# A change to a kernel

A Trainium2 kernel in raw Bass. Each change is traced through the code before it is run; then its result is given, and at the end why.

## The inputs

From the reference program:

~~~python
kernel_name = 'mk_gnn_preln_d2_gnn_r16_5e939a'
~~~

The reference program's inputs, by name, type and shape:

~~~text
x: float32 [6250, 256]
src: int32 [106250]
dst: int32 [106250]
edge_type_8: int32 [106250]
L0_gnn_W_rel: float32 [3, 8, 256, 256]
L0_gnn_W_root: float32 [3, 256, 256]
L0_gnn_bias: float32 [3, 256]
L1_gnn_Wv: float32 [256, 256]
L1_gnn_bv: float32 [256]
L1_gnn_wq: float32 [256]
L1_gnn_bq: float32 []
L1_gnn_wk: float32 [256]
L1_gnn_bk: float32 []
~~~

## The kernel

This version passes the check below. Parts that the changes do not touch are left out, as marked.

~~~python
import numpy as np
import concourse.bass as bass
from concourse import mybir
from contextlib import ExitStack
F32 = mybir.dt.float32
I32 = mybir.dt.int32
ALU = mybir.AluOpType
ACT = mybir.ActivationFunctionType
AX = mybir.AxisListType
P = 128
EPS = 1e-5
SLOPE = 0.2
FAR = 1e30
LEAST_MAX = -1e29
def gnn_program(nc, x, src, dst, etype, w_rel, w_root, bias, wv, bv, wq, bq, wk, bk, out):
    N, D = x.shape
    E = src.shape[0]
    L, R = w_rel.shape[0], w_rel.shape[1]
    K = D // P
    NT = (N + P - 1) // P
    LAST = N - (NT - 1) * P
    PAIRS = NT // 2
    assert NT % 2 == 1 and D == K * P and R % 2 == 0
    USES = [PAIRS + 1, PAIRS]
    TROWS = NT * P * R
    HROW = D + 4
    TW = R * D
# ... lines 28 to 30 left out
    KEPT = -(-(RUN - N // P + 5) // 8) * 8
# ... lines 32 to 37 left out
    FIRST_BLOCKS = (KM + 1) // 2
    GROUP = 4
    CH = -(-NCH // (2 * GROUP)) * 2 * GROUP
    GROUPS = CH // GROUP
    RINGS = 10
    RING = GROUP * RINGS
    MEAN = -(-(E - N) * P // N)
    SLOTS = -(-(MEAN + P) // P) + 1
    HELD = SLOTS + 1
    PIECES = -(-HELD // GROUP)
    LAG = 8
    AT_ONCE = 7
    RELEASES = GROUPS - RINGS
    HALF = GROUPS // 2
    STEP = min(SLOTS, (CH - SLOTS) // NT)
# ... lines 53 to 55 left out
    PLAN = -(-(SLOTS + PIECES) // 8) * 8
    BATCH = 16
    PARTED = 1
    assert SLOTS <= CH and HELD + 2 * GROUP <= RING and HALF <= P and NCH == CH <= COLS and 0 < FAR_PAD
    assert PIECES == -(-SLOTS // GROUP)
    assert (SLOTS + GROUP - 2) // GROUP + 1 <= LAG < RINGS and PIECES >= 3
    assert 1 < KM and FIRST_BLOCKS * P <= 512
    PAD_DST = 1e6
    RINGS_PAST = CH // RING
    def slots_of(c, end=HELD):
        return range(GROUP * c, min(GROUP * (c + 1), end))
    def gathered(c):
        return slots_of(c, SLOTS)
    def uses(g):
        return -(-(GROUPS - g) // RINGS)
    tables = [nc.dram_tensor(f"table{l}", (TROWS, D), F32, kind="Internal").ap() for l in range(L)]
    tables_by_node = [t.rearrange("(n r) d -> n (r d)", r=R) for t in tables]
# ... lines 73 to 79 left out
    with ctx:
        def sb(name, shape, dt=F32):
            return ctx.enter_context(nc.sbuf_tensor(name, shape, dt))
        def sem(name):
            return ctx.enter_context(nc.semaphore(name))
# ... lines 85 to 87 left out
        root = sb("root", [P, NT, D])
# ... lines 89 to 91 left out
        stage = sb("stage", [P, 2, TW])
# ... lines 93 to 95 left out
        back = sb("back", [P, 2, TW])
        loops = sb("loops", [P, NT, R])
# ... lines 98 to 105 left out
        xT = sb("xT", [P, 2, K, P])
        first_T = sb("first_T", [P, 2, K, P])
# ... lines 108 to 113 stand in the diff
        key = sb("key", [P, NT + 1])
# ... lines 115 to 122 left out
        credit = sb("credit", [1, 96])
# ... lines 124 to 127 left out
        denom = sb("denom", [P, 3])
        ident = sb("ident", [P, P])
        ones = sb("ones", [P, P])
# ... lines 131 to 135 left out
        need = sb("need", [1, GROUPS], I32)
# ... lines 137 to 140 left out
        weights = wide[:, 0:K * (R + 1) * D].rearrange("p (k w) -> p k w", k=K)
# ... lines 142 to 146 left out
        def past_attn(cols):
            part = stage_row[:, own[0]:own[0] + cols]
# ... lines 149 to 151 left out
        h_row = past_attn(2 * HROW).rearrange("p (b d) -> p b d", b=2)
# ... lines 153 to 158 stand in the diff
        def room(rows, cols, dt=F32):
            part = ring[0:rows, at[0]:at[0] + cols]
            at[0] += cols
            return part if dt == F32 else part.bitcast(dt)
# ... lines 163 to 172 left out
        passed = room(1, NT * RINGS_PAST).rearrange("p (t j) -> p t j", j=RINGS_PAST)
        rounds, slot_number, wraps = room(1, NT), room(1, SLOTS), room(1, NT * SLOTS)
# ... lines 175 to 182 stand in the diff
        desk = masks[:, :, :, :].rearrange("p b s n -> p (b s n)")
        is_loop, step_up, counts_f, loop_rest = (desk[:, RUN * k:RUN * (k + 1)] for k in (0, 1, 2, 4))
        words, moved = (desk[:, RUN * k:RUN * (k + 1)].bitcast(I32) for k in (2, 1))
# ... lines 186 to 197 stand in the diff
        coded, run_step, closed, runs_kept, chunks_loaded = (
            sem("coded"), sem("run_step"), sem("closed"), sem("runs_kept"), sem("chunks_loaded"))
# ... lines 200 to 206 stand in the diff
        ranges_ready, below_ready, counted = sem("ranges_ready"), sem("below_ready"), sem("counted")
# ... lines 208 to 212 left out
        plan_marked, plan_reduced, need_reduced = sem("plan_marked"), sem("plan_reduced"), sem("need_reduced")
# ... lines 214 to 225 left out
        xT_ready = sems("xT_ready", 2)
        transformed = sems("transformed", 2)
        evacuated = sems("evacuated", NB)
        stored = sems("stored", 2)
        features_stored, features_loaded = sems("features_stored", 2), sems("features_loaded", 2)
        landed = sems("landed", RINGS)
        in_order = sem("in_order")
        added = sem("added")
# ... lines 234 to 243 stand in the diff
        others_ready = sems("others_ready", 2)
# ... lines 245 to 253 left out
        attn_ready = sems("attn_ready", PIECES)
# ... lines 255 to 259 left out
        far_mask, far_aggregated, far_done = sem("far_mask"), sem("far_aggregated"), sem("far_done")
        f_listed, f_landed, f_localised = sem("f_listed"), sem("f_landed"), sem("f_localised")
        f_mask, f_masked, f_turned, f_scored, f_done = (
            sem("f_mask"), sem("f_masked"), sem("f_turned"), sem("f_scored"), sem("f_done"))
        f_top, f_neg, f_exp, f_inverse = sem("f_top"), sem("f_neg"), sem("f_exp"), sem("f_inverse")
        f_back, f_attn, f_aggregated = sem("f_back"), sem("f_attn"), sem("f_aggregated")
        f_scaled = sem("f_scaled")
        def settle(eng, *values):
            for value in values:
                if not isinstance(value, int):
                    eng.lower_val(value)
# ... lines 271 to 278 stand in the diff
        code_i = desk[:, RUN * 3:RUN * 4].bitcast(I32)
# ... lines 280 to 293 stand in the diff
                skip_runtime_bounds_check_because="ring offsets and group counts, clamped where they are computed")
            return values[0:SLOTS], [groups & AT_MOST_GROUPS for groups in values[SLOTS:SLOTS + PIECES]]
# ... lines 296 to 312 left out
        full_n = [HALF, 2, NT]
# ... lines 314 to 340 left out
        def _(pool):
# ... lines 342 to 349 left out
            def step(instruction):
                steps[0] += 1
                instruction.then_inc(prep_step, 1)
                pool.wait_ge(prep_step, steps[0])
# ... lines 354 to 374 left out
            step(pool.iota(ring_starts, [[RING, RINGS_PAST]], base=RING, channel_multiplier=0,
                           allow_small_or_imprecise_dtypes=True))
            step(pool.iota(slot_number, [[1, SLOTS]], base=0, channel_multiplier=0,
                           allow_small_or_imprecise_dtypes=True))
            step(pool.iota(piece_end, [[GROUP, PIECES]], base=2 * GROUP - 1, channel_multiplier=0,
                           allow_small_or_imprecise_dtypes=True))
# ... lines 381 to 387 stand in the diff
                rest = E - first - RUNS * RUN
                pool.dma_start(to[0:RUNS, :], of[first:first + RUNS * RUN].rearrange("(p e) -> p e", e=RUN)
                               ).then_inc(edges_loaded, 16)
                pool.dma_start(to[RUNS:RUNS + 1, 0:rest], of[first + RUNS * RUN:E].unsqueeze(0)).then_inc(edges_loaded, 16)
# ... lines 392 to 445 left out
            pool.tensor_scalar(passed, passed, 0.0, None, ALU.is_ge).then_inc(plan_marked, 1)
            by_piece = [1, NT, PIECES]
            step(pool.tensor_tensor(piece_ends, at_start.unsqueeze(2).to_broadcast(by_piece),
                                    piece_end.unsqueeze(1).to_broadcast(by_piece), ALU.add))
            pool.tensor_copy(piece_ends_i, piece_ends).then_inc(plan_marked, 1)
# ... lines 451 to 464 stand in the diff
                _, begins = nc.values_load_multi_w_load_instructions(
                    starts[0:1, first:end], engines=[pool.engine], min_val=0, max_val=CH - SLOTS,
                    skip_runtime_bounds_check_because="first chunks, clamped where they are computed")
# ... lines 468 to 544 left out
        def _(sp):
# ... lines 546 to 610 left out
            def relay(l):
                counts = []
                for n in range(GROUPS):
                    sp.wait_ge(landed[n % RINGS], 16 * GROUP * (l * uses(n % RINGS) + n // RINGS + 1))
                    sp.sem_inc(in_order, 1)
                    m = n - LAG
                    if 0 <= m < RELEASES:
# ... lines 618 to 632 stand in the diff
                    load_weights(l + 1)
                else:
                    for k in range(K):
                        sp.dma_start(wv_sb[:, k, :], wv[k * P:(k + 1) * P, :]).then_inc(params_loaded, 16)
                relay(l)
            relay(L)
            for b in range(2):
# ... lines 640 to 649 stand in the diff
            for k, counted_by_dma in enumerate(by_dma, len(by_one)):
                nc.vector.memset(credit[:, k:k + 1], 0.0).then_inc(counted_by_dma, 16 * CREDIT)
# ... lines 652 to 662 left out
            def normalise(of, use, b):
# ... lines 664 to 709 stand in the diff
# ... lines 710 to 715 left out
# ... lines 716 to 722 stand in the diff
                instruction.then_inc(run_step, 1)
                dve.wait_ge(run_step, ordered[0])
# ... lines 725 to 827 left out
            before_layers_at(tile_before_layers, (
                (SOME // 2 * 2, from_here_later), *((closing(k), step) for k, step in enumerate(closings)),
# ... lines 830 to 836 stand in the diff
# ... lines 837 to 839 left out
                nc.vector.tensor_scalar(tile_kinds[:, g % 2, at_pair, :], tile_base[:, 0:NT], loop_base[:, k:k + 1],
                                        loop_kind[:, k:k + 1], ALU.is_equal, ALU.mult).then_inc(node_masks_ready, 1)
# ... lines 842 to 863 left out
            def far_conv_block(number, k, i):
# ... lines 865 to 869 left out
                nc.vector.tensor_tensor(root[:, i, :], sum_ps[0][:, 0:D], root[:, i, :], ALU.add
                                        ).then_inc(far_done, 1)
                settle(dve, CREDIT + number + 1)
# ... lines 873 to 886 stand in the diff
                                        ).then_inc(z_ready[b], 1)
            def next_table(l, i, j, b):
                evacuate(l + 1, i, (l + 1) * USES[b] + j, b)
            for l in range(L - 1):
# ... lines 891 to 903 left out
                next_table(l, NT - 1, PAIRS, 0)
# ... lines 905 to 915 stand in the diff
                settle(dve, i + 1)
                dve.wait_ge(residual_ready, i + 1)
# ... lines 918 to 923 left out
            def to_attention(i, j, b):
                dve.wait_ge(h_ready[b], CREDIT + j + 1)
                dve.wait_ge(h_stored[b], 16 * CREDIT + 16 * j)
# ... lines 927 to 940 stand in the diff
# ... lines 941 to 1038 left out
            def denominator(i):
                dve.wait_ge(exp_ready, PIECES * (i + 1))
                nc.vector.tensor_reduce(denom[:, 0:1], chunk_sum[:, :], AX.X, ALU.add).then_inc(denom_step, 1)
                dve.wait_ge(denom_step, 3 * i + 1)
                nc.vector.tensor_scalar(denom[:, 1:2], denom[:, 0:1], far_sum[:, bass.ds(i, 1)], None, ALU.add
                                        ).then_inc(denom_step, 1)
# ... lines 1045 to 1053 stand in the diff
            MIDDLE = PIECES - 1
# ... lines 1055 to 1072 left out
        def _(act):
            def relu_turned(use, b, freed, count):
# ... lines 1075 to 1094 stand in the diff
                act.wait_ge(dst_turned, 1)
                first = FIRST_BLOCKS * P
                nc.scalar.copy(dst_T[:, 0:first], sum_ps[0][:, 0:first]).then_inc(dst_ready, 1)
                nc.scalar.copy(dst_T[:, first:COLS], sum_ps[1][:, 0:COLS - first]).then_inc(dst_ready, 1)
# ... lines 1099 to 1101 left out
            def keep_broken():
                act.wait_ge(broken_summed, 1)
                nc.scalar.copy(broken, sum_ps[1][:, 0:1]).then_inc(broken_copied, 1)
            act.wait_ge(consts_ready, CONSTS)
            deviation(0)
# ... lines 1107 to 1153 stand in the diff
                    load_features(i, b)
                if l == L - 1:
                    if not isinstance(i, int) or i > 1:
                        settle(act, i - 1)
                        act.wait_ge(residual_ready, i - 1)
                    load_x(i, b, last)
# ... lines 1160 to 1174 stand in the diff
                    act.wait_ge(far_done, CREDIT + (l + 1) * nb * NT)
                    act.wait_ge(consts_ready, CONSTS)
                if l in (0, L - 1):
                    for b in range(2):
                        act.wait_ge(stored[b], table_stored(l + 1, b, USES[b] * (l + 1)))
# ... lines 1180 to 1204 stand in the diff
# ... lines 1205 to 1265 left out
            def attend(i, b, last=False, store=None, build=True):
                settle(act, i + 1)
                act.wait_ge(neg_max_ready, i + 1)
                for c in range(PIECES + 2):
# ... lines 1270 to 1277 stand in the diff
                        if c == PIECES and build:
# ... lines 1279 to 1283 left out
                        store()
# ... lines 1285 to 1292 stand in the diff
                act.wait_ge(h_stored[b], 16 * CREDIT + 16 * USES[b])
# ... lines 1294 to 1307 left out
        def _(pe):
            pe.wait_ge(consts_ready, CONSTS)
            def turn(use, b):
                pe.wait_ge(z_ready[b], CREDIT + use + 1)
# ... lines 1312 to 1343 stand in the diff
                    last = nc.tensor.transpose(sum_ps[b][:, at_block * P:(at_block + 1) * P],
# ... lines 1345 to 1352 left out
            def sum_starts():
                pe.wait_ge(dst_ready, 2)
                pe.wait_ge(counted, 1)
                nc.tensor.matmul(sum_ps[0][:, 0:NT], ones[:, :], count, start=True, stop=True).then_inc(starts_summed, 1)
# ... lines 1357 to 1359 left out
                                 ).then_inc(broken_summed, 1)
# ... lines 1361 to 1367 stand in the diff
                    last = nc.tensor.matmul(bank[NB - 1][:, 0:NT], node_masks[:, g % 2, k, :], tile_kinds[:, g % 2, k, :],
# ... lines 1369 to 1386 left out
            def sum_tile(l, where, j, b, pieces=range(PIECES)):
                slots, groups = where
                use = l * USES[b] + j
                if l == 0 and pieces[0] == 0:
                    pe.wait_ge(features_loaded[b], 16 * (use + 1))
                    for k in range(K):
                        nc.tensor.matmul(sum_ps[b][:, 0:D], first_T[:, b, k, :], first_root[:, k, :],
# ... lines 1394 to 1416 stand in the diff
                for i in range(1, NT):
# ... lines 1418 to 1420 left out
                    upcoming = next_table(l, i - 1, (i - 1) // 2, 1 - b, i + 1 if i < NT - 1 else None)
# ... lines 1422 to 1490 left out
            def add_piece(where, i, b, c):
                settle(pe, CREDIT + i + 1)
                pe.wait_ge(attn_ready[c], CREDIT + i + 1)
                for s in slots_of(c):
# ... lines 1495 to 1501 stand in the diff
                settle(pe, CREDIT + j)
# ... lines 1503 to 1534 left out
~~~

## The check

Each version is built for the chip and then run in the instruction-level simulator with its race detector on. The run must end, and the outputs must be finite and agree with the reference within bounds. A version can fail by a data race, a semaphore race, a deadlock, NaN or inf, wrong values, a read of memory that it has not written, or a refusal by the build. The simulator fills memory that was never written with NaN and refuses most reads of bytes that still belong to an earlier tile.

## Change 1, to the kernel above

~~~diff
--- before.py
+++ after.py
@@ -108,6 +108,7 @@
         first_root = sb("first_root", [P, K, D])
         bias_row = sb("bias_row", [P, D])
         bv_row = sb("bv_row", [P, D])
+        loop_sum = sb("loop_sum", [P, D])
         wq_row = sb("wq_row", [P, D])
         wk_row = sb("wk_row", [P, D])
         bqk = sb("bqk", [P, 2])
@@ -153,6 +154,8 @@
         product, summed = past_attn(D), past_attn(D)
         assert own[0] <= 2 * TW
         own_rows = back[:, 0, 0:2 * HROW].rearrange("p (b d) -> p b d", b=2)
+        loaded_back = back[:, 0, :].rearrange("p (r d) -> p r d", r=R)
+        weighted = back[:, 1, :].rearrange("p (r d) -> p r d", r=R)
         def slot(s, width=HROW):
             return ring[:, s * HROW:s * HROW + width]
         at = [0]
@@ -175,8 +178,8 @@
         slot_at = room(1, NT * SLOTS)
         piece_end = room(1, PIECES)
         piece_ends, piece_ends_i = (room(1, NT * PIECES, of).rearrange("p (t c) -> p t c", c=PIECES) for of in (F32, I32))
-        limit, five = room(HALF, 2), room(HALF, NT)
-        past, need_sum, need_part = (room(HALF, 2 * NT).rearrange("p (j t) -> p j t", t=NT) for _ in range(3))
+        limit, tiles_to = room(HALF, 2), room(HALF, NT)
+        past, need_sum = (room(HALF, 2 * NT).rearrange("p (j t) -> p j t", t=NT) for _ in range(2))
         need_f = room(HALF, 2)
         need_i = room(HALF, 2, I32)
         assert at[0] <= RING * HROW
@@ -186,12 +189,12 @@
         assert 5 * RUN <= 2 * WIDTH
         CREDIT = 1
         CONSTS = 10
+        EARLY = 2
         sum_ps = [ctx.enter_context(nc.psum_tensor(f"sum_ps{b}", [P, 512], F32)) for b in range(2)]
         turn_ps = ctx.enter_context(nc.psum_tensor("turn_ps", [P, K, P], F32))
         NB = R // 2 + 1
         bank = [ctx.enter_context(nc.psum_tensor(f"bank{q}", [P, 512], F32)) for q in range(NB)]
         score_ps, attn_ps = bank[0:2], bank[2:4]
-        loop_ps = bank[0][:, 0:D]
         consts_ready = sem("consts_ready")
         prep_step = sem("prep_step")
         edges_loaded = sem("edges_loaded")
@@ -200,7 +203,8 @@
         far_kept = sem("far_kept")
         loops_listed, node_masks_ready, loops_added, loops_known = (
             sem("loops_listed"), sem("node_masks_ready"), sem("loops_added"), sem("loops_known"))
-        root_step, back_step = sem("root_step"), sem("back_step")
+        back_step = sem("back_step")
+        banks_copied, banks_read, rooted = sem("banks_copied"), sem("banks_read"), sem("rooted")
         back_loaded = sems("back_loaded", 2)
         own_loaded = sems("own_loaded", 2)
         runs_measured = sem("runs_measured")
@@ -234,10 +238,9 @@
         released = sem("released")
         mask_ready = sems("mask_ready", 2)
         mask_distance = sems("mask_distance", 2)
-        summed_ready, residual_ready = sem("summed_ready"), sem("residual_ready")
+        residual_ready = sem("residual_ready")
         h_ready = sems("h_ready", 2)
         h_biased = sems("h_biased", 2)
-        dot_ready = sem("dot_ready")
         qk_ready = sems("qk_ready", 2)
         h_stored = sems("h_stored", 2)
         code_shifted = sem("code_shifted")
@@ -271,8 +274,8 @@
             eng.wait_ge(consts_ready, CONSTS)
         def weights_of(l):
             return 16 * (K + 1) + 16 * (2 * K + 1) * l
-        def loops_done(tile, types):
-            return R * (tile + 1) + types
+        def transforms(use, b):
+            return CREDIT + NB * min(use, USES[b]) + 2 * max(use - USES[b], 0)
         EDGE_LOADS = 8
         FAR_STORES = 6
         CHUNK_LOADS = 2 * (bool(KEPT // P) + bool(KEPT % P))
@@ -280,14 +283,14 @@
         dst_kept = desk[:, 0:COLS]
         def columns(t, c):
             return t[:, GROUP * P * c:min(GROUP * P * (c + 1), WIDTH)]
-        def pieces_done(l, tile):
-            return CREDIT + (l * NT + tile + 1) * PIECES
+        def tile_added(l, tile):
+            return CREDIT + l * NT + tile + 1
         def bank_of_table(l, q):
             return tables_by_node[l][(NT - 1) * P:NT * P, 512 * q:512 * (q + 1)]
         def table_stored(l, b, uses):
-            return 16 * (CREDIT + uses + (l * (R // 2 - 1) if b == (NT - 1) % 2 else 0))
+            return 16 * (CREDIT + uses + (R // 2 - 1 + l - 1 if l and b == (NT - 1) % 2 else 0))
         AT_MOST_GROUPS = (1 << GROUPS.bit_length()) - 1
-        AT_MOST_PIECES = (1 << (NT * PIECES).bit_length()) - 1
+        AT_MOST_TILES = (1 << NT.bit_length()) - 1
         def load_plan(eng, i):
             _, values = nc.values_load_multi_w_load_instructions(
                 plan[0:1, bass.ds(i * PLAN, PLAN)], engines=[eng.engine], min_val=0, max_val=(RING - 1) * HROW,
@@ -381,7 +384,7 @@
             step(pool.memset(piece_end[:, PIECES - 1:PIECES], float(SLOTS - 1 + GROUP)))
             step(pool.iota(limit, [[GROUP, 2]], base=GROUP - 1, channel_multiplier=2 * GROUP,
                            allow_small_or_imprecise_dtypes=True))
-            step(pool.iota(five, [[PIECES, NT]], base=0, channel_multiplier=0, allow_small_or_imprecise_dtypes=True))
+            step(pool.iota(tiles_to, [[1, NT]], base=1, channel_multiplier=0, allow_small_or_imprecise_dtypes=True))
             pool.wait_ge(weights_loaded, weights_of(0))
             pool.wait_ge(x_some, 16)
             for to, of, first in ((dst_i, dst, 0), (next_i, dst, 1), (src_i, src, 0), (type_i, etype, 0)):
@@ -451,14 +454,8 @@
             step(pool.tensor_tensor(past, limit.unsqueeze(2).to_broadcast(full_n),
                                     first_f[0:HALF, :].unsqueeze(1).to_broadcast(full_n), ALU.subtract))
             step(pool.tensor_scalar(need_sum, past, 0.0, None, ALU.is_ge))
-            step(pool.tensor_tensor(need_part, need_sum, five.unsqueeze(1).to_broadcast(full_n), ALU.mult))
-            step(pool.tensor_tensor(need_sum, need_sum, need_part, ALU.add))
-            for k in range(1, PIECES):
-                step(pool.tensor_scalar(need_part, past, float(GROUP * k), None, ALU.is_ge))
-                if k < PIECES - 1:
-                    step(pool.tensor_tensor(need_sum, need_sum, need_part, ALU.add))
-                else:
-                    pool.tensor_tensor(need_sum, need_sum, need_part, ALU.add).then_inc(plan_marked, 1)
+            pool.tensor_tensor(need_sum, need_sum, tiles_to.unsqueeze(1).to_broadcast(full_n), ALU.mult
+                               ).then_inc(plan_marked, 1)
             pool.wait_ge(dst_ready, 2)
             for first in range(0, NT, AT_ONCE):
                 end = min(first + AT_ONCE, NT)
@@ -618,15 +615,17 @@
                         if m % BATCH == 0:
                             end = min(m + BATCH, GROUPS)
                             _, counts = nc.values_load_multi_w_load_instructions(
-                                need[0:1, m:end], engines=[sp.engine], min_val=1, max_val=NT * PIECES,
-                                skip_runtime_bounds_check_because="counts of pieces, largest over the tiles")
-                        value = (counts[m % BATCH] & AT_MOST_PIECES) + (CREDIT + l * NT * PIECES)
+                                need[0:1, m:end], engines=[sp.engine], min_val=1, max_val=NT,
+                                skip_runtime_bounds_check_because="counts of tiles")
+                        value = (counts[m % BATCH] & AT_MOST_TILES) + (CREDIT + l * NT)
                         settle(sp, value)
                         sp.wait_ge(added, value)
                         sp.sem_inc(released, 1)
             for l in range(L):
                 for q in range(NB):
-                    sp.wait_ge(evacuated[q], CREDIT + NT * (l + 1))
+                    sp.wait_ge(evacuated[q], CREDIT + NT)
+                for tiles_done in (banks_copied, banks_read, rooted):
+                    sp.wait_ge(tiles_done, CREDIT + NT * l)
                 for b in range(2):
                     sp.wait_ge(stored[b], table_stored(l + 1, b, USES[b] * (l + 1)))
                 if l < L - 1:
@@ -640,10 +639,8 @@
                 sp.wait_ge(out_stored[b], 16 * CREDIT + 16 * USES[b])
         @block.vector
         def _(dve):
-            for k, counted_by_type in enumerate((root_step, back_step)):
-                nc.vector.memset(credit[:, 92 + k:93 + k], 0.0).then_inc(counted_by_type, R)
             by_one = (*z_ready, *turned, *transformed, *h_ready, *evacuated, *h_biased, *scored, *out_ready,
-                      *attn_ready, added, far_done, f_done, f_scored, f_attn)
+                      *attn_ready, added, banks_copied, banks_read, rooted, far_done, f_done, f_scored, f_attn)
             for k, counted_by_one in enumerate(by_one):
                 nc.vector.memset(credit[:, k:k + 1], 0.0).then_inc(counted_by_one, CREDIT)
             by_dma = (*stored, *h_stored, *out_stored, *features_stored, *x_later)
@@ -664,46 +661,37 @@
                 dve.wait_ge(turned[b], CREDIT + use)
                 nc.vector.tensor_scalar(z[:, b, :], of, mean_var[:, 0:1], rstd[:, 0:1], ALU.subtract, ALU.mult
                                         ).then_inc(z_ready[b], 1)
-            def evacuate(l, i, use, b, first=False):
+            def evacuate_first(i, use, b):
                 q = R // 2 - 1
-                if not first:
-                    add_loops(l, i, use, b, range(0, R - 2))
                 dve.wait_ge(transformed[b], CREDIT + NB * use + q + 1)
+                dve.wait_ge(stored[b], table_stored(0, b, use))
+                nc.vector.tensor_copy(stage[:, b, 512 * q:512 * (q + 1)], bank[q][:, :]).then_inc(evacuated[q], 1)
+                nc.vector.tensor_copy(root[:, i, :], bias_row[:, :]).then_inc(evacuated[NB - 1], 1)
+            def by_type(of):
+                return of.rearrange("p (t d) -> p t d", d=D)
+            def over_types(of):
+                return of.rearrange("p t d -> p d t")
+            def loop_weights(i, first, end):
+                return loops[:, i, first:end].unsqueeze(2).to_broadcast([P, end - first, D])
+            def evacuate(l, i, use, b):
+                tiles = (l - 1) * NT + i
+                for q in range(R // 2):
+                    dve.wait_ge(transformed[b], transforms(use, b) + (1 if q < EARLY else 2))
+                    nc.vector.tensor_tensor(weighted[:, 2 * q:2 * q + 2, :], by_type(bank[q][:, :]),
+                                            loop_weights(i, 2 * q, 2 * q + 2), ALU.mult)
                 dve.wait_ge(stored[b], table_stored(l, b, use))
-                nc.vector.tensor_copy(stage[:, b, 512 * q:512 * (q + 1)], bank[q][:, :]).then_inc(evacuated[q], 1)
-                if first:
-                    nc.vector.tensor_copy(root[:, i, :], bias_row[:, :]).then_inc(evacuated[NB - 1], 1)
-                    return
-                add_loops(l, i, use, b, range(R - 2, R))
-                dve.wait_ge(transformed[b], CREDIT + NB * use + NB)
-                settle(dve, loops_done((l - 1) * NT + i, R))
-                dve.wait_ge(root_step, loops_done((l - 1) * NT + i, R))
-                nc.vector.tensor_tensor(root[:, i, :], bank[NB - 1][:, 0:D], root[:, i, :], ALU.add
-                                        ).then_inc(evacuated[NB - 1], 1)
-            def loop_weight(i, t):
-                return loops[:, bass.ds(i, 1), t]
-            def add_loops(l, i, use, b, types):
-                for t in types:
-                    if t % 2 == 0 and t // 2 < R // 2 - 1:
-                        settle(dve, CREDIT + l * NT + i + 1)
-                        dve.wait_ge(evacuated[t // 2], CREDIT + l * NT + i + 1)
-                    if t:
-                        settle(dve, loops_done((l - 1) * NT + i, t))
-                        dve.wait_ge(root_step, loops_done((l - 1) * NT + i, t))
-                    nc.vector.scalar_tensor_tensor(root[:, i, :], bank[t // 2][:, t % 2 * D:(t % 2 + 1) * D], loop_weight(i, t),
-                                                   root[:, i, :] if t else bias_row[:, :], ALU.mult, ALU.add
-                                                   ).then_inc(root_step, 1)
+                nc.vector.tensor_copy(stage[:, b, 512 * q:512 * (q + 1)], bank[q][:, :]).then_inc(banks_read, 1)
+                dve.wait_ge(banks_read, CREDIT + tiles + 1)
+                in_order_step(nc.vector.tensor_reduce(root[:, i, :], over_types(weighted), AX.X, ALU.add))
+                nc.vector.tensor_tensor(root[:, i, :], bank[NB - 1][:, 0:D], root[:, i, :], ALU.add).then_inc(rooted, 1)
             def add_first_loops(i, j, b):
                 dve.wait_ge(back_loaded[b], 16 * (j + 1))
-                for t in range(R):
-                    if t:
-                        settle(dve, loops_done(i, t))
-                        dve.wait_ge(back_step, loops_done(i, t))
-                    nc.vector.scalar_tensor_tensor(root[:, i, :] if t == R - 1 else loop_ps, back[:, b, t * D:(t + 1) * D],
-                                                   loop_weight(i, t), loop_ps if t else root[:, i, :], ALU.mult, ALU.add
-                                                   ).then_inc(back_step, 1)
-                settle(dve, loops_done(i, R))
-                dve.wait_ge(back_step, loops_done(i, R))
+                nc.vector.tensor_tensor(loaded_back, loaded_back, loop_weights(i, 0, R), ALU.mult).then_inc(back_step, 1)
+                dve.wait_ge(back_step, 3 * i + 1)
+                nc.vector.tensor_reduce(loop_sum[:, :], over_types(loaded_back), AX.X, ALU.add).then_inc(back_step, 1)
+                dve.wait_ge(back_step, 3 * i + 2)
+                nc.vector.tensor_tensor(root[:, i, :], loop_sum[:, :], root[:, i, :], ALU.add).then_inc(back_step, 1)
+                dve.wait_ge(back_step, 3 * i + 3)
             def first_norm(i, j, b):
                 statistics(root[:, i, :], i)
                 normalise(root[:, i, :], j, b)
@@ -716,7 +704,7 @@
             def tile_before_layers(j, b):
                 wait_later(j, b)
                 first_norm(2 * j + b + 1, j + b, 1 - b)
-                evacuate(0, 2 * j + b, j, b, first=True)
+                evacuate_first(2 * j + b, j, b)
             ordered = [0]
             def in_order_step(instruction):
                 ordered[0] += 1
@@ -830,7 +818,7 @@
                 (place(0), chunk_ranges), (place(1), keep_code),
                 (place(1), count_below), *((place(2 + k), step) for k, step in enumerate(takings)),
                 (place(7), any_broken), (place(2 + len(takings)), read_loops), (place(13), plan_sums)))
-            evacuate(0, NT - 1, PAIRS, 0, first=True)
+            evacuate_first(NT - 1, PAIRS, 0)
             for k in range(LOOPS):
                 g, at_pair = divmod(k, GROUP)
                 if at_pair == 0 and g >= 2:
@@ -873,14 +861,16 @@
                 dve.wait_ge(far_done, CREDIT + number + 1)
             def conv_head(l):
                 for q in (0, NB - 1):
-                    dve.wait_ge(evacuated[q], CREDIT + NT * (l + 1))
+                    dve.wait_ge(evacuated[q], CREDIT + NT)
+                for tiles_done in (banks_copied, rooted):
+                    dve.wait_ge(tiles_done, CREDIT + NT * l)
                 with dve.If(nb > 0):
                     further(dve, lambda k, i: far_conv_block((l * nb + k) * NT + i, k, i))
             def sum_up(l, i, j, b, loops_first=True):
                 if l == 0 and loops_first:
                     add_first_loops(i, j, b)
-                settle(dve, pieces_done(l, i))
-                dve.wait_ge(added, pieces_done(l, i))
+                settle(dve, tile_added(l, i))
+                dve.wait_ge(added, tile_added(l, i))
                 use = (l + 1) * USES[b] + j
                 dve.wait_ge(turned[b], CREDIT + use)
                 nc.vector.tensor_tensor(z[:, b, :], sum_ps[b][:, 0:D], root[:, i, :], ALU.add
@@ -905,11 +895,9 @@
             conv_head(L - 1)
             dve.wait_ge(params_loaded, 16 * (5 + K))
             def sum_and_normalise(i, j, b, last=False):
-                settle(dve, pieces_done(L - 1, i))
-                dve.wait_ge(added, pieces_done(L - 1, i))
-                nc.vector.tensor_tensor(summed[:, :], sum_ps[b][:, 0:D], root[:, i, :], ALU.add
-                                        ).then_inc(summed_ready, 1)
-                dve.wait_ge(summed_ready, i + 1)
+                settle(dve, tile_added(L - 1, i))
+                dve.wait_ge(added, tile_added(L - 1, i))
+                in_order_step(nc.vector.tensor_tensor(summed[:, :], sum_ps[b][:, 0:D], root[:, i, :], ALU.add))
                 dve.wait_ge(x_loaded[b], 16 * (j + 1))
                 nc.vector.scalar_tensor_tensor(root[:, i, :], summed[:, :], 0.0, x_tile[:, b, :], ALU.max, ALU.add
                                                ).then_inc(residual_ready, 1)
@@ -927,14 +915,12 @@
                 nc.vector.tensor_tensor(h_row[:, b, 0:D], bank[b][:, 0:D], bv_row[:, :], ALU.add
                                         ).then_inc(h_biased[b], 1)
                 dve.wait_ge(h_biased[b], CREDIT + j + 1)
-                for k, row in enumerate((wq_row, wk_row)):
-                    nc.vector.scalar_tensor_tensor(product[:, :], h_row[:, b, 0:D], 1.0, row[:, :], ALU.mult, ALU.mult,
-                                                   accum_out=denom[:, k:k + 1]).then_inc(dot_ready, 1)
-                    dve.wait_ge(dot_ready, 2 * i + k + 1)
-                nc.vector.tensor_scalar(h_row[:, b, D:D + 1], denom[:, 0:1], bqk[:, 0:1], None, ALU.add
-                                        ).then_inc(qk_ready[b], 1)
-                nc.vector.tensor_scalar(key[:, bass.ds(i, 1)], denom[:, 1:2], bqk[:, 1:2], None, ALU.add
-                                        ).then_inc(qk_ready[b], 1)
+                for k, (row, to) in enumerate(((wq_row, product), (wk_row, summed))):
+                    last = nc.vector.scalar_tensor_tensor(to, h_row[:, b, 0:D], 1.0, row[:, :], ALU.mult, ALU.mult,
+                                                          accum_out=denom[:, k:k + 1])
+                in_order_step(last)
+                nc.vector.tensor_scalar(h_row[:, b, D:D + 1], denom[:, 0:1], bqk[:, 0:1], None, ALU.add)
+                nc.vector.tensor_scalar(key[:, bass.ds(i, 1)], denom[:, 1:2], bqk[:, 1:2], None, ALU.add)
                 nc.vector.tensor_scalar(low_key[:, bass.ds(i, 1)], denom[:, 1:2], bqk[:, 1:2], SLOPE, ALU.add, ALU.mult
                                         ).then_inc(qk_ready[b], 1)
             sum_and_normalise(0, 0, 0)
@@ -1045,9 +1031,9 @@
                 dve.wait_ge(denom_step, 3 * i + 2)
                 nc.vector.reciprocal(denom[:, 2:3], denom[:, 1:2]).then_inc(denom_step, 1)
             def finish(i, j, b):
-                settle(dve, pieces_done(L, i))
+                settle(dve, tile_added(L, i))
                 dve.wait_ge(denom_step, 3 * i + 3)
-                dve.wait_ge(added, pieces_done(L, i))
+                dve.wait_ge(added, tile_added(L, i))
                 dve.wait_ge(out_stored[b], 16 * CREDIT + 16 * j)
                 nc.vector.scalar_tensor_tensor(z[:, b, :], sum_ps[b][:, 0:D], denom[:, 2:3], root[:, i, :],
                                                ALU.mult, ALU.add).then_inc(out_ready[b], 1)
@@ -1075,20 +1061,24 @@
                 act.wait_ge(turned[b], CREDIT + use + 1)
                 act.wait_ge(freed, CREDIT + count)
                 nc.scalar.activation(xT[:, b, :, :], turn_ps[:, :, :], ACT.Relu).then_inc(xT_ready[b], 1)
-            def evacuate(l, use, b, bank_done=None):
+            def evacuate_first(use, b):
                 for q in range(R // 2 - 1):
                     act.wait_ge(transformed[b], CREDIT + NB * use + q + 1)
                     if q == 0:
-                        act.wait_ge(stored[b], table_stored(l, b, use))
-                    if q and bank_done:
-                        bank_done(q - 1)
+                        act.wait_ge(stored[b], table_stored(0, b, use))
                     nc.scalar.copy(stage[:, b, 512 * q:512 * (q + 1)], bank[q][:, :]).then_inc(evacuated[q], 1)
+            def evacuate(l, use, b):
+                act.wait_ge(stored[b], table_stored(l, b, use))
+                for q in range(R // 2 - 1):
+                    act.wait_ge(transformed[b], transforms(use, b) + (1 if q < EARLY else 2))
+                    last = nc.scalar.copy(stage[:, b, 512 * q:512 * (q + 1)], bank[q][:, :])
+                last.then_inc(banks_copied, 1)
             def deviation(t):
                 act.wait_ge(mv_ready, t + 1)
                 nc.scalar.activation(std[:, :], mean_var[:, 1:2], ACT.Sqrt, bias=eps[:, 0:1]).then_inc(std_ready, 1)
             def tile_before_layers(j, b):
                 deviation(2 * j + b + 1)
-                evacuate(0, j, b)
+                evacuate_first(j, b)
                 act.wait_ge(features_stored[1 - b], 16 * CREDIT + 16 * (j + b))
                 relu_turned(j + b, 1 - b, transformed[1 - b], NB * (j + b))
             def keep_destinations():
@@ -1107,47 +1097,49 @@
             relu_turned(0, 0, transformed[0], 0)
             before_layers_at(tile_before_layers, (
                 (place(3), keep_destinations), (place(5), keep_starts), (place(9), keep_broken)))
-            evacuate(0, PAIRS, 0)
+            evacuate_first(PAIRS, 0)
             for b in range(2):
                 act.wait_ge(features_stored[b], 16 * CREDIT + 16 * USES[b])
             act.wait_ge(loops_listed, 1)
             load_extra_blocks(act)
             nb = extra(act)
             def store_table(l, i, b):
-                settle(act, CREDIT + NT * l + i + 1)
-                for q in range(R // 2):
-                    act.wait_ge(evacuated[q], CREDIT + NT * l + i + 1)
+                tiles = (l - 1) * NT + i + 1
+                act.wait_ge(banks_copied, CREDIT + tiles)
+                act.wait_ge(banks_read, CREDIT + tiles)
                 act.dma_start(tables_by_node[l][bass.ds(i * P, P), :], stage[:, b, :]).then_inc(stored[b], 16)
+            def store_last(l, b):
+                part = 512 * (R // 2 - 1)
+                to = tables_by_node[l][(NT - 1) * P:NT * P, :]
+                act.wait_ge(banks_copied, CREDIT + l * NT)
+                act.dma_start(to[:, 0:part], stage[:, b, 0:part]).then_inc(stored[b], 16)
+                act.wait_ge(banks_read, CREDIT + l * NT)
+                act.dma_start(to[:, part:TW], stage[:, b, part:TW]).then_inc(stored[b], 16)
             def relu_sum(l, j, b):
                 use = (l + 1) * USES[b] + j
-                relu_turned(use, b, transformed[b], NB * use)
+                relu_turned(use, b, transformed[b], transforms(use, b) - CREDIT)
             def next_table(l, i, j, b, last=False):
-                use = (l + 1) * USES[b] + j
-                if not last:
-                    evacuate(l + 1, use, b)
+                evacuate(l + 1, (l + 1) * USES[b] + j, b)
+                if last:
+                    store_last(l + 1, b)
+                else:
                     store_table(l + 1, i, b)
-                    return
-                def store_bank(q):
-                    act.wait_ge(evacuated[q], CREDIT + NT * (l + 2))
-                    act.dma_start(bank_of_table(l + 1, q), stage[:, b, 512 * q:512 * (q + 1)]).then_inc(stored[b], 16)
-                evacuate(l + 1, use, b, store_bank)
-                for q in range(R // 2 - 2, R // 2):
-                    store_bank(q)
             def load_features(i, b):
                 act.dma_start(first_T[:, b, :, :].rearrange("p k n -> p (k n)"), features[bass.ds(i * P, P), :]
                               ).then_inc(features_loaded[b], 16)
-            def load_back(i, b):
-                if not isinstance(i, int) or i > 1:
-                    settle(act, loops_done(i - 2, R))
-                    act.wait_ge(back_step, loops_done(i - 2, R))
-                act.dma_start(back[:, b, :], tables_by_node[0][bass.ds(i * P, P), :]).then_inc(back_loaded[b], 16)
+            def load_back(l, i, b):
+                if l:
+                    return
+                if i:
+                    act.wait_ge(back_step, 3 * i - 1)
+                act.dma_start(back[:, 0, :], tables_by_node[0][bass.ds(i * P, P), :]).then_inc(back_loaded[b], 16)
             def load_x(i, b, last=False):
                 rows = LAST if last else P
                 base = (NT - 1) * P if last else i * P
                 act.dma_start(x_tile[0:rows, b, :], x[bass.ds(base, rows), :]).then_inc(x_loaded[b], 16)
             def build_mask(l, i, j, b, last=False):
                 if l or not isinstance(i, int) or i > 1:
-                    freed = pieces_done(l, i - 2) if not isinstance(i, int) or i else pieces_done(l, -1)
+                    freed = tile_added(l, i - 2) if not isinstance(i, int) or i else tile_added(l, -1)
                     settle(act, freed)
                     act.wait_ge(added, freed)
                 if l == 0:
@@ -1160,15 +1152,13 @@
                 for s in range(SLOTS):
                     instruction = nc.scalar.activation(masks[:, b, s, :], node_row[:, :], ACT.Abs, scale=-1.0,
                                                        bias=local[:, bass.ds(i, 1), s])
-                    if s % GROUP == GROUP - 1 or s == SLOTS - 1:
-                        instruction.then_inc(mask_distance[b], 1)
+                instruction.then_inc(mask_distance[b], 1)
+                settle(act, l * USES[b] + j + 1)
+                act.wait_ge(mask_distance[b], l * USES[b] + j + 1)
                 for c in range(PIECES):
-                    settle(act, PIECES * (l * USES[b] + j) + c + 1)
-                    act.wait_ge(mask_distance[b], PIECES * (l * USES[b] + j) + c + 1)
                     part = masks[:, b, gathered(c)[0]:gathered(c)[-1] + 1, :]
-                    nc.scalar.activation(part, part, ACT.Relu, scale=-1.0, bias=1.0).then_inc(mask_ready[b], 1)
-                if l == 0:
-                    load_back(i, b)
+                    instruction = nc.scalar.activation(part, part, ACT.Relu, scale=-1.0, bias=1.0)
+                instruction.then_inc(mask_ready[b], 1)
             def conv_head(l):
                 with act.If(nb > 0):
                     settle(act, CREDIT + (l + 1) * nb * NT)
@@ -1180,25 +1170,21 @@
                 build_mask(l, 0, 0, 0)
             for l in range(L - 1):
                 conv_head(l)
+                load_back(l, 0, 0)
                 build_mask(l, 1, 0, 1)
-                for j in range(0, PAIRS - 1):
-                    relu_sum(l, j, 0)
-                    build_mask(l, 2 * j + 2, j + 1, 0)
-                    next_table(l, 2 * j, j, 0)
-                    relu_sum(l, j, 1)
-                    build_mask(l, 2 * j + 3, j + 1, 1)
-                    next_table(l, 2 * j + 1, j, 1)
-                relu_sum(l, PAIRS - 1, 0)
-                build_mask(l, NT - 1, PAIRS, 0)
-                next_table(l, NT - 3, PAIRS - 1, 0)
-                relu_sum(l, PAIRS - 1, 1)
-                next_table(l, NT - 2, PAIRS - 1, 1)
-                relu_sum(l, PAIRS, 0)
-                next_table(l, NT - 1, PAIRS, 0, last=True)
+                load_back(l, 1, 1)
+                for i in range(NT):
+                    j, b = divmod(i, 2)
+                    relu_sum(l, j, b)
+                    if i + 2 < NT:
+                        build_mask(l, i + 2, j + 1, b)
+                    next_table(l, i, j, b, last=i == NT - 1)
+                    if i + 2 < NT:
+                        load_back(l, i + 2, b)
             def relu_normalised(j, b):
                 relu_turned(L * USES[b] + j, b, h_ready[b], j)
             def store_h(i, j, b):
-                act.wait_ge(qk_ready[b], 3 * (j + 1))
+                act.wait_ge(qk_ready[b], j + 1)
                 act.dma_start(h_table[bass.ds(i * P, P), :], h_row[:, b, :]).then_inc(h_stored[b], 16)
             def relu_and_store(i, j, b, upcoming):
                 relu_normalised(j, b)
@@ -1270,8 +1256,8 @@
                     if c < PIECES:
                         exponentials(b, c)
                     if c == 1 and not last and store:
-                        settle(act, pieces_done(L, i - 1))
-                        act.wait_ge(added, pieces_done(L, i - 1))
+                        settle(act, tile_added(L, i - 1))
+                        act.wait_ge(added, tile_added(L, i - 1))
                         load_own(i + 1, 1 - b)
                     if c >= 2:
                         copy_weights(i, c - 2)
@@ -1285,8 +1271,8 @@
                 if build:
                     for piece in range(LATE, PIECES):
                         build_piece(i + 2, b, piece)
-            settle(act, pieces_done(L - 1, NT - 1))
-            act.wait_ge(added, pieces_done(L - 1, NT - 1))
+            settle(act, tile_added(L - 1, NT - 1))
+            act.wait_ge(added, tile_added(L - 1, NT - 1))
             for c in range(PIECES):
                 build_piece(0, 0, c)
             for b in range(2):
@@ -1312,32 +1298,43 @@
                 for k in range(K):
                     last = nc.tensor.transpose(turn_ps[:, k, :], z[:, b, k * P:(k + 1) * P], ident[:, :])
                 last.then_inc(turned[b], 1)
-            def transform(step, use, b, banks, first=False, lead=False, between=None):
-                found = None
+            def transform_first(step, use, b, banks):
                 if banks[0] == 0:
                     pe.wait_ge(xT_ready[b], use + 1)
                 for q in banks:
                     pe.wait_ge(evacuated[q], CREDIT + step)
                     if step == 0:
                         pe.wait_ge(first_weights[q], 16 * K)
-                    if not first and q < R // 2 and not lead:
-                        pe.wait_ge(root_step, loops_done(step - NT - 1, 2 * q + 2))
-                    width = min(512, (R + 1) * D - 512 * q)
                     for k in range(K):
-                        last = nc.tensor.matmul(bank[q][:, 0:width], xT[:, b, k, :],
-                                                weights[:, k, 512 * q:512 * q + width],
+                        last = nc.tensor.matmul(bank[q][:, :], xT[:, b, k, :], weights[:, k, 512 * q:512 * (q + 1)],
                                                 start=(k == 0), stop=(k == K - 1))
-                    last.then_inc(transformed[b], 2 if first and q == NB - 2 else 1)
+                    last.then_inc(transformed[b], 2 if q == NB - 2 else 1)
+            def transform(tiles, use, b, between=None):
+                found = None
+                pe.wait_ge(xT_ready[b], use + 1)
+                pe.wait_ge(banks_copied, CREDIT + tiles)
+                pe.wait_ge(banks_read, CREDIT + tiles)
+                for q in range(NB - 1):
+                    for k in range(K):
+                        last = nc.tensor.matmul(bank[q][:, :], xT[:, b, k, :], weights[:, k, 512 * q:512 * (q + 1)],
+                                                start=(k == 0), stop=(k == K - 1))
+                    if q == EARLY - 1:
+                        last.then_inc(transformed[b], 1)
                     if q == 0 and between:
                         found = between()
+                pe.wait_ge(rooted, CREDIT + tiles)
+                for k in range(K):
+                    nc.tensor.matmul(bank[NB - 1][:, 0:D], xT[:, b, k, :], weights[:, k, R * D:(R + 1) * D],
+                                     start=(k == 0), stop=False)
+                nc.tensor.matmul(bank[NB - 1][:, 0:D], ones[0:1, :], bias_row[0:1, :], start=False, stop=True
+                                 ).then_inc(transformed[b], 1)
                 return found
             AHEAD = list(range(NB - 2))
-            REST = list(range(NB - 2, NB))
-            FIRST_REST = REST[:-1]
+            FIRST_REST = [NB - 2]
             def tile_before_layers(j, b):
-                transform(2 * j + b, j, b, AHEAD, lead=True)
+                transform_first(2 * j + b, j, b, AHEAD)
                 turn(j + b, 1 - b)
-                transform(2 * j + b, j, b, FIRST_REST, first=True)
+                transform_first(2 * j + b, j, b, FIRST_REST)
             def turn_edges(of, done):
                 for m in range(KM):
                     b, at_block = divmod(m, FIRST_BLOCKS)
@@ -1361,7 +1358,7 @@
             turn(0, 0)
             before_layers_at(tile_before_layers, (
                 (place(0), turn_code), (place(2), turn_destinations), (place(4), sum_starts), (place(8), sum_broken)))
-            transform(NT - 1, PAIRS, 0, AHEAD + FIRST_REST, first=True)
+            transform_first(NT - 1, PAIRS, 0, AHEAD + FIRST_REST)
             for g in range(LOOPS // GROUP):
                 pe.wait_ge(node_masks_ready, 2 * GROUP * (g + 1))
                 for k in range(GROUP):
@@ -1394,23 +1391,23 @@
                                          start=(k == 0), stop=False)
                 for c in pieces:
                     settle(pe, l * GROUPS + groups[c])
-                    pe.wait_ge(mask_ready[b], PIECES * use + c + 1)
+                    pe.wait_ge(mask_ready[b], use + 1)
                     pe.wait_ge(in_order, l * GROUPS + groups[c])
                     for s in gathered(c):
                         last = nc.tensor.matmul(sum_ps[b][:, 0:D], masks[:, b, s, :], at_offset(slots[s]),
                                                 start=(s == 0 and l > 0), stop=(s == SLOTS - 1))
+                if pieces[-1] == PIECES - 1:
                     last.then_inc(added, 1)
             def turn_sum(l, j, b):
                 turn((l + 1) * USES[b] + j, b)
             def next_table(l, i, j, b, upcoming=None):
-                if l == 0 and i < NT - 1:
-                    settle(pe, loops_done(i + 1, R))
-                    pe.wait_ge(back_step, loops_done(i + 1, R))
-                return transform((l + 1) * NT + i, (l + 1) * USES[b] + j, b, AHEAD + REST,
-                                 between=None if upcoming is None else lambda: load_plan(pe, upcoming))
+                return transform(l * NT + i, (l + 1) * USES[b] + j, b,
+                                 None if upcoming is None else lambda: load_plan(pe, upcoming))
             for l in range(L - 1):
                 far_conv(l)
                 pe.wait_ge(weights_loaded, weights_of(l + 1))
+                for q in range(NB):
+                    pe.wait_ge(evacuated[q], CREDIT + NT)
                 sum_tile(l, load_plan(pe, 0), 0, 0)
                 where = load_plan(pe, 1)
                 turn_sum(l, 0, 0)
@@ -1495,7 +1492,8 @@
                     last = nc.tensor.matmul(sum_ps[b][:, 0:D], attn_slot(s),
                                             at_offset(where[0][s]) if s < SLOTS else own_rows[:, b, 0:D],
                                             start=(s == 0), stop=(s == HELD - 1))
-                last.then_inc(added, 1)
+                if c == PIECES - 1:
+                    last.then_inc(added, 1)
             def attend(i, j, b, last=False):
                 next_j = j if b == 0 else j + 1
                 where = load_plan(pe, i)
~~~

### Trace

1. Hunks in order.
 - SBUF: `loop_sum` [P, D] is added. `loaded_back` views back[:, 0], `weighted` views back[:, 1].
 - Plan: `five` and `need_part` give way to `tiles_to`.
 - Constants and semaphores: EARLY = 2. `loop_ps`, `root_step`, `summed_ready` and `dot_ready` go; `banks_copied`, `banks_read` and `rooted` come.
 - `transforms`, `tile_added` and `table_stored` change the counts; `added` counts tiles, not pieces.
 - SP: `need` is in tiles, with new waits per layer.
 - DVE: credits, `evacuate_first`, `evacuate`, `add_first_loops`, `to_attention`.
 - ACT: `evacuate`, `store_table`, `store_last`, `load_back`, `build_mask`, the layer loop.
 - PE: `transform_first`, `transform` with a bias matmul, one `added` increment per tile.

2. Shapes. Each bank holds two types of D columns, so 2·D = 512 and D = 256. `bank` has NB = R // 2 + 1 members beside `sum_ps` (2) and `turn_ps` (1), so eight banks allow NB = 5, R = 8. `by_type(bank[q])` is [P, 2, 256], the weights broadcast to the same shape, and `weighted` is [P, 8, 256] = TW columns. `loop_sum` costs 1 KiB per partition, while three room regions shrink to two. Shapes agree.

3. Does `transforms` match the increments? `transform_first` gives one for each of banks 0..2 and two for bank 3: five per use, equal to NB. The later `transform` gives one after q = 1 and one after the bias matmul: two. For b = 0 with use = USES[0], `transforms` is 1 + 5·USES[0], so the readers wait for one or two more. For the next use it is two higher. `relu_sum` subtracts CREDIT, and `relu_turned` adds it back. Counts hold.

4. Does `table_stored` match? Table 0 leaves R // 2 - 1 = 3 extras on the last parity. `store_last` makes two DMAs, hence one extra per later table. The formula gives 0 for l = 0, 3 for l = 1, 4 for l = 2. SP's `table_stored(l + 1, ...)` at l = 0 needs 3 extras. This closes.

5. Can `load_back` overwrite rows in use, now that one half serves all tiles? For i = 1 it waits `back_step` >= 2; each tile gives three increments, and the second is the reduce that last reads `loaded_back`. For i = 2 it waits for 5, which is tile 1's reduce. For i = NT - 1 it waits for 3·NT - 4, tile NT - 2's reduce. `add_first_loops` waits `back_loaded[b]` at 16·(j + 1), so loads precede reads. The load of tile i + 1 is issued before ACT's `next_table(i)`, so no cycle shows. DVE's calling order is in left-out lines.

6. Is the bias term right? `ones[0:1, :]` by `bias_row[0:1, :]` adds the row to each of 128 outputs. The group has `start=(k == 0)` and ends with `stop=True`, in bank NB - 1, guarded by `rooted`. SP waits `rooted` >= CREDIT + NT·l before `load_weights(l + 1)`, and PE waits `weights_of(l + 1)`. The bias sum stays in one fp32 group. No fault.

7. Can the release by whole tiles stall a layer's sum? Group m waits for the last tile t with first[t] <= 4m + 3. That tile's last group is at most m + (SLOTS + 2) // 4, and the assertion makes this at most m + 7. `relay` has already counted group m + 8 when it waits. A layer's sums close. In attention, `add_piece` increments only at c == PIECES - 1; how scoring of the next tile interleaves is in left-out lines, so nothing is concluded there.

8. Masks: one `mask_distance` and one `mask_ready` increment per use, waited at l·USES[b] + j + 1 and use + 1. `freed` for i = 0 is CREDIT + l·NT, the previous layer's last tile. `store_h` now waits j + 1, matching one `qk_ready` increment. `credit` gains three one-counters and drops columns 92 and 93; the total length is not printed.

9. PE's reuse of banks: `transform` waits `banks_copied` and `banks_read` at CREDIT + tiles before bank 0. `banks_read` sits on DVE's copy of bank 3, issued after the four multiplies; the Trainium skill's PSUM page calls ScalarE and VectorE queues strict FIFO, with engine-attached increments on completion. PE against both readers is ordered.

10. ACT against DVE on the same bank. ACT does `act.wait_ge(transformed[b], transforms(use, b) + (1 if q < EARLY else 2))`, then `nc.scalar.copy(stage..., bank[q][:, :])` for q = 0, 1, 2. DVE waits for the same value, then multiplies `by_type(bank[q][:, :])` for q = 0..3. First later tile, q = 0: both gates open on PE's increment after bank 1. Does anything put one after the other? The `stored` wait is on ACT before its loop but on DVE after the multiplies; it concerns DMA, not the other engine.

11. The removed block had the edge: `dve.wait_ge(evacuated[t // 2], CREDIT + l * NT + i + 1)` before DVE read any bank that ACT copied. With it, DVE read bank 0 only after ACT's copy of bank 0. The new `banks_copied` is waited on by PE, by `store_table`, and by DVE only in `conv_head`; DVE's `evacuate` never waits on it within the tile.

12. Does it matter when both only read? The Trainium skill's PSUM page says two engines on one bank and quadrant at once raise PSUM_COLLISION, and counts ScalarE read with VectorE read, with wrong data returned. Both accesses cover all 128 partitions and the whole bank. Banks 0 and 1 open on one event, bank 2 on the next, for every tile of every later table, so overlap is readily reached. Bank 3 is read by DVE alone and bank 4 only by DVE's root sum, so those are clear.

13. Weighing: counts, reuse and layer releases close on printed lines; the attention release remains unseen. The ACT copy and DVE multiply of banks 0..2 have no order at all, where the earlier version had an explicit one. A PSUM bank conflict is expected to be reported first. The remaining doubt is whether the detector flags a pair of reads.

Verdict before the run: it fails with a data race (chance of passing: 42 in 100).

### Result

The version failed with a data race.

~~~text
PsumBankConflict: PSUM bank conflict (core 0): Activation READ(bank0) and the earlier DVE READ(bank0) both use PSUM bank 3, partitions 0-31, and nothing orders them: the earlier instruction is DVE instruction #553 and engine Activation is only synchronized with DVE instructions through #549.
Prior Instruction I-21529 : DVE TensorTensor wait:S[transformed0]>=127 out=[dt.float32@back_set+2048:[[4096, 128], [1, 512]]] in=[dt.float32@bank0_set:[[512, 128], [1, 512]], dt.float32@loops_set:[[392, 128], [1, 2], [0, 256]]] op=AluOpType.mult 
Current Instruction I-38747 : ACT TensorCopy wait:S[transformed0]>=127 out=[dt.float32@stage_set:[[4096, 128], [1, 512]]] in=[dt.float32@bank0_set:[[512, 128], [1, 512]]] 
~~~

## Trying a fix

Steps 10 to 12 found it. `bank0` is PSUM bank 3, and 127 is 1 + 5·25 + 1: tile 0's first gate, shared by ACT's copy and DVE #553. DVE needs back the edge that step 11 names, as one `banks_copied` wait before its multiplies.

~~~diff
--- before.py
+++ after.py
@@ -676,4 +676,5 @@
             def evacuate(l, i, use, b):
                 tiles = (l - 1) * NT + i
+                dve.wait_ge(banks_copied, CREDIT + tiles + 1)
                 for q in range(R // 2):
                     dve.wait_ge(transformed[b], transforms(use, b) + (1 if q < EARLY else 2))
~~~

ACT raises `banks_copied` once per tile, on its last copy, so CREDIT + tiles + 1 puts all three copies before the multiplies. ACT's next copies follow PE's next transform, which waits for `banks_read`. ACT's copy needs `stored` and earlier sums, not this tile's multiply, so no cycle shows. The old code had the same direction. The call order in left-out lines and faults hidden in far convolution or attention remain the risk. Chance of passing: 77 in 100.

The patched version deadlocked.

~~~text
DeadlockException: Deadlock detected!
simulate(): machine quiescent with 13 timeline(s) still parked — deadlock:
  Core 0: SP waits for PE, PE waits for DVE, DVE waits for SP.
  The program has branches, so an instruction said to be still to come may never run.
  Core 0: SP is stuck at I-18380 (EventSemaphore): added (Sem187) is 150 and must be >= 151. PE I-76969 (Matmult, kernel.py:1493) would add 1, but comes 9 instructions after I-76953, where PE is stuck; 46 more instructions would add to it.
  Core 0: PE is stuck at I-76953 (EventSemaphore, just before kernel.py:1451): masked1 (Sem206) is 9 and must be >= 10. DVE I-26478 (TensorSc
~~~

### A second try, on top of the first

The bank fault is gone, and a second one that it hid shows; the message is cut at DVE's instruction. SP waits for `added` 151: with L = 3 likely, CREDIT + 3·49 + 3, all of attention's tile 2. PE waits for `masked1` 10, likely tile 3's fifth piece, before tile 2's last `add_piece`. DVE likely waits for that piece's group in `in_order`. `relay` stops at release m with group m + 8 counted. Piece four got through, so the fifth, at most one group later, needs m + 9. The removed piece counts let m go after tile 2's early pieces; `tiles_to` waits for the tile. A repair must count one group more first. `LAG` 9 does so, still below `RINGS`, since group m + 9 reuses group m - 1's place.

~~~diff
--- before.py
+++ after.py
@@ -46,5 +46,5 @@
     HELD = SLOTS + 1
     PIECES = -(-HELD // GROUP)
-    LAG = 8
+    LAG = 9
     AT_ONCE = 7
     RELEASES = GROUPS - RINGS
~~~

Group m + 9 needs only release m - 1, which `relay` makes one turn earlier, and m still reaches RELEASES - 1, at n = GROUPS - 2. Tile 3's last piece can then be counted before SP waits for tile 2. Two risks remain: neighbouring tiles more than about 18 chunks apart would need m + 10, which ten rings cannot hold, and Pool's left-out release waits may go by more than one group. Chance of passing: 69 in 100.

The patched version passed the check.

The passing run bears out both patches together, for these inputs; it was not run on a chip. The bank fault is cured by its edge; the deadlock is cured for these inputs. The first patch adds more order than needed: DVE's multiply from `bank[3]`, which ACT's `evacuate` does not copy, now waits too. Group releases wait one turn longer. "Must count one group more" is false: the version before the change passed with `LAG` 8 and piece counts. Tile 3's piece and its `in_order` wait are inferred from left-out lines and a cut message; the `LAG` assertion still bounds one tile, not two.

## Why change 1 failed

The rule comes from the Trainium skill's PSUM page: two engines may not touch one PSUM bank and quadrant unordered, two reads included. Before the change, `dve.wait_ge(evacuated[t // 2], ...)` put DVE's reads after ACT's copies.

The second fault has a rule of its own: where a consumer scores the next tile before it finishes the current one, a release that waits for the whole current tile must not hold back the count that admits the next tile's last groups. Before the change, `need` and `added` went by pieces, so a group could be released in mid-tile.

A chip is exposed to the first fault too: the PSUM page measured ScalarE-read with VectorE-read raising PSUM_COLLISION with wrong data. This kernel on a chip is not run.

The trace in hindsight. The forecast was right, and by the real cause. Steps 10 and 11 decided it, and step 12 supplied the rule for two reads. One remark is false: step 8 says that the total length of `credit` is not printed, but the kernel prints `credit = sb("credit", [1, 96])`; only the number of counters laid out in it is unprinted. Step 11's list of waiters on `banks_copied` is incomplete: SP and `store_last` wait on it as well, but no DVE edge follows inside the tile. The result settles step 13's doubt: the detector does flag a pair of reads. Step 7 rightly left the attention release open: the first try's run deadlocked there. Its bound covers a single tile, which is enough for a layer's sums but not where the next tile is scored early. The patched version's pass shows no cycle from DVE's calling order, which step 5 left open.

To carry over. When a change lets a second engine read or write a PSUM bank and quadrant that another engine uses, check that some chain of waits, direct or through a third engine, puts one access after the other; a shared wait on the producer does not order two readers. When it makes a release coarser, recount how far ahead the consumer needs data before that release can come.
